# A change to a kernel

A Trainium2 kernel in raw Bass. Each change is traced through the code before it is run; then its result is given, and at the end why.

## The inputs

From the reference program:

~~~python
kernel_name = 'mk_decoder_postln_d1_seqx_r4_3ec612'
~~~

The reference program's inputs, by name, type and shape:

~~~text
x: float32 [8, 256, 256]
ctx_1024: float32 [8, 256, 256]
L0_attn_w_qkv: float32 [256, 768]
L0_attn_b_qkv: float32 [768]
L0_attn_w_proj: float32 [256, 256]
L0_attn_b_proj: float32 [256]
L0_xattn_Wq: float32 [256, 256]
L0_xattn_Wk: float32 [256, 256]
L0_xattn_Wv: float32 [256, 256]
L0_xattn_gru_wih: float32 [768, 256]
L0_xattn_gru_whh: float32 [768, 256]
L0_xattn_gru_bih: float32 [768]
L0_xattn_gru_bhh: float32 [768]
L0_xattn_slot_norm_w: float32 [256]
L0_xattn_input_norm_w: float32 [256]
L0_ffn_expert_sel: float32 [16, 256]
L0_ffn_keys: float32 [16, 256, 64]
L0_ffn_values: float32 [16, 64, 256]
L0_ffn_route_scale: float32 [1]
~~~

## The kernel

This version passes the check below. Parts that the changes do not touch are left out, as marked.

~~~python
from contextlib import ExitStack
import concourse.bass as bass
from concourse import mybir
F32, F32R, BF16 = mybir.dt.float32, mybir.dt.float32r, mybir.dt.bfloat16
ALU = mybir.AluOpType
ACT = mybir.ActivationFunctionType
AX = mybir.AxisListType
B, T, D = 8, 256, 256
P = 128
H, DH = 16, 16
NT = T // P
NC = D // P
# ... lines 13 to 27 left out
K_ROWS = 2 * 3 * DH
CROSS_LINKS = UNITS * 2 + 2 * 2
EXPERT_LINKS = 2 * 11
EXPERT_LINKS_BEFORE = 9
def due(per, i, k, back=0, step=1):
    return (i * per + (1 - back) * per + k) * step
def pair_of(quad, c):
    return 2 * (quad % 4) + c
def after(engine, signal, count):
    if count > 0:
        engine.wait_ge(signal, count)
def decoder_layer(nc, x, xT, ctx, w_qkv, w_proj, wq, wk, wv, wihT, whhT, eselT, keys, values, cols, lines, out):
    stack = ExitStack()
    with stack:
        def sb(name, shape, dt=F32, where=stack):
            return where.enter_context(nc.sbuf_tensor(name, shape, dt))
        def sem(name):
            return stack.enter_context(nc.semaphore(name))
        events = []
        passed = sem("passed")
        def event(name, per, step=1):
            events.append((sem(name), per * step))
            return events[-1][0]
        ident = sb("ident", [P, P])
        ident16 = sb("ident16", [P, P], BF16)
        mask16 = sb("mask16", [P, 4, P], BF16)
        mask32 = sb("mask32", [P, P])
        mean_col = sb("mean_col", [P, 1])
        half_neg = sb("half_neg", [P, 2])
        warm = sb("warm", [P, 1])
        qk_w_hl = sb("qk_w_hl", [P, 2, NC, D], F32R)
        v_w_hl = sb("v_w_hl", [P, 2, NC, G3], F32R)
        whhT_hl = sb("whhT_hl", [P, 2, NC, G3], F32R)
        eselT_hl = sb("eselT_hl", [P, 2, NC, NE], F32R)
        cols_sb = sb("cols_sb", [P, 21])
        lines_sb = sb("lines_sb", [P, 2, D])
        bq_col, bih_col, bhh_col = cols_sb[:, 0:4], cols_sb[:, 4:10], cols_sb[:, 10:16]
        slot_col, input_col, route_col = cols_sb[:, 16:18], cols_sb[:, 18:20], cols_sb[:, 20:21]
        bv_row, bp_row = lines_sb[:, 0, :], lines_sb[:, 1, :]
        brz_col = sb("brz_col", [P, 4])
        x1T = sb("x1T", [P, NC, B * T])
        s1 = ExitStack()
        sa = ExitStack()
        wqkv_hl = sb("wqkv_hl", [P, 2, 3, NC, D], F32R, where=sa)
        xT_in = sb("xT_in", [P, NC, 2 * T], where=sa)
        xT_hl = sb("xT_hl", [P, 2, NC, 2 * T], F32R, where=sa)
        q_hl = sb("q_hl", [P, 2, 2, NC, T], F32R, where=sa)
        k_hl = sb("k_hl", [P, 2, 2, NC, T], F32R, where=sa)
        sa.close()
        sx = ExitStack()
        hid_hl = sb("hid_hl", [P, 2, 2, NH, T], F32R, where=sx)
        hid = sb("hid", [P, HIDDEN, 2, T], where=sx)
        sx.close()
        vg_hl = sb("vg_hl", [P, 2, 2, 6, D], F32R)
        junk = sb("junk", [P, 2, NT, D])
        cT_hl = sb("cT_hl", [P, 2, NC, T], F32R)
        kT_hl = sb("kT_hl", [P, 2, 2, NC, T], F32R)
        c_in = sb("c_in", [P, 2, NT, D])
        c_ss = sb("c_ss", [P, 2, NT])
        c_ms = sb("c_ms", [P, 2, NT])
        c_rs = sb("c_rs", [P, 2, NT])
        c_now = sb("c_now", [P, 2, NT])
# ... lines 90 to 96 stand in the diff
        sy = ExitStack()
        x2f = sb("x2f", [P, 2, NT, D], where=sy)
        sy.close()
        sq = sb("sq", [P, NC, T])
        rs_bc = sb("rs_bc", [P, 2, T])
        attn = sb("attn", [P, 2, NT, T])
        attn_hl = sb("attn_hl", [P, 2, 2, NT, T], F32R)
        gate_r = sb("gate_r", [P, NC, T])
# ... lines 105 to 111 stand in the diff
        stats1 = sb("stats1", [P, NT, 6], where=s1)
        mv1 = sb("mv1", [P, 2, NT, 2], where=s1)
        std1 = sb("std1", [P, 2, 2, NT], where=s1)
        inv = sb("inv", [P, NT, H], where=s1)
        s0 = ExitStack()
        st_qkv = sb("st_qkv", [P, 3, NC, D], where=s0)
        st_proj = sb("st_proj", [P, NC, D], where=s0)
        st_wq = sb("st_wq", [P, NC, D], where=s0)
        st_wk = sb("st_wk", [P, NC, D], where=s0)
        st_hhT = sb("st_hhT", [P, NC, G3], where=s0)
        st_esel = sb("st_esel", [P, NC, NE], where=s0)
        sb("st_rest", [P, 2 * 2 * T - NC * NE], where=s0)
        st_wv = sb("st_wv", [P, NC, D], where=s0)
        s0.close()
        pT0 = sb("pT0", [P, 3, 4, T], where=s1)
        pT1 = sb("pT1", [P, 3, 4, P], where=s1)
        a_sb = sb("a_sb", [P, 2, 2 * T], where=s1)
        y_nat = sb("y_nat", [P, NT, D], where=s1)
        y_hl = sb("y_hl", [P, 2, NC, T], F32R, where=s1)
        su = ExitStack()
        spot = sb("spot", [P, 6, K_ROWS], F32R, where=su)
        spot_col = sb("spot_col", [P, 2, DH], where=su)
        su.close()
        u1 = sb("u1", [P, 2, NT, D], where=s1)
        s1.close()
        q_rows = nc.dram_tensor("q_rows", (B, 8, 48, NC * T), F32, kind="Internal").ap()
        k_rows = nc.dram_tensor("k_rows", (B, 8, 48, NC * T), F32, kind="Internal").ap()
        sk = ExitStack()
        st_keys = sb("st_keys", [P, NC, NE * EH], where=sk)
        st_values = sb("st_values", [P, NH, D], where=sk)
        sk.close()
        u3 = sb("u3", [P, NT, D])
        y_out = sb("y_out", [P, 2, NT, D])
        stats3 = sb("stats3", [P, NT, 6])
        mv3 = sb("mv3", [P, NT, 2])
        std3 = sb("std3", [P, 2, NT])
        logT = sb("logT", [NE, 2, T])
        x2T_hl = sb("x2T_hl", [P, 2, 2, NC, T], F32R)
        sv = ExitStack()
        spread32 = sb("spread32", [P, NH, P], where=sv)
        sv.close()
        values_hl = sb("values_hl", [P, 2, NH, D], F32R)
        x2 = sb("x2", [P, B * NT, D])
        keys_hl = sb("keys_hl", [P, 2, NC, NE * EH], F32R)
        prb = sb("prb", [P, NT, 24])
        prbx = sb("prbx", [P, NT, 24])
        top8 = sb("top8", [P, NT, 8])
        gate = sb("gate", [P, NT, NE])
        gsum = sb("gsum", [P, NT])
        ginv = sb("ginv", [P, NT])
        gateT_hl = sb("gateT_hl", [P, 2, T], F32R)
        spread = sb("spread", [P, NH, P], F32R)
        st = ExitStack()
        st_ihT = sb("st_ihT", [P, NC, G3], where=st)
        st.close()
        s2 = ExitStack()
        hidden = sb("hidden", [P, NC, T], where=s2)
        s_max = sb("s_max", [P, 2, NT], where=s2)
        s_sum = sb("s_sum", [P, 2, NT], where=s2)
        s_inv = sb("s_inv", [P, 2, NT], where=s2)
        tot = sb("tot", [P, T], where=s2)
        inv_tot = sb("inv_tot", [P, T], where=s2)
        cand = sb("cand", [P, NC, T], where=s2)
        diff = sb("diff", [P, NC, T], where=s2)
        stats2 = sb("stats2", [P, 2 * NT, 6], where=s2)
        mv2 = sb("mv2", [P, 2 * NT, 2], where=s2)
        std2 = sb("std2", [P, 2, 2, NT], where=s2)
        s2.close()
        bank = [stack.enter_context(nc.psum_tensor(f"bank{n}", [P, 512], F32)) for n in range(8)]
        def halves(b):
            return bank[b][:, :].rearrange("p (a n) -> p a n", a=2)
        w_in = [sem(f"w_in{n}") for n in range(9)]
        consts = sem("consts")
        prep_mm = sem("prep_mm")
        prep_act = sem("prep_act")
        prep_pool = sem("prep_pool")
        prep_dve = sem("prep_dve")
        ffn_in, ffn_hi, ffn_lo = sem("ffn_in"), sem("ffn_hi"), sem("ffn_lo")
        x_arr = [sem(f"x_arr{j}") for j in range(2)]
        xT_arr, xT_hi, xT_lo = sem("xT_arr"), sem("xT_hi"), sem("xT_lo")
        xr_ok = sem("xr_ok")
        q_mm, q_hi, q_lo = sem("q_mm"), sem("q_hi"), sem("q_lo")
        k_mm, k_hi, k_lo = sem("k_mm"), sem("k_hi"), sem("k_lo")
# ... lines 195 to 200 stand in the diff
        n_mm, max_ok = sem("n_mm"), sem("max_ok")
        neg_mm, neg_ok = sem("neg_mm"), sem("neg_ok")
        neg_in = [sem(f"neg_in{h}") for h in range(2)]
        t_mm, exp_ok, sel_ok, pv_mm = sem("t_mm"), sem("exp_ok"), sem("sel_ok"), sem("pv_mm")
        a_ok, yT_mm, inv_ok, yn_ok = sem("a_ok"), sem("yT_mm"), sem("inv_ok"), sem("yn_ok")
        y_mm, y_hi, y_lo = sem("y_mm"), sem("y_hi"), sem("y_lo")
        pr_mm, u1_ok = sem("pr_mm"), sem("u1_ok")
        ln1, var1, rstd1, x1_ok = sem("ln1"), sem("var1"), sem("rstd1"), sem("x1_ok")
        x1T_mm, x1T_ok = sem("x1T_mm"), sem("x1T_ok")
        c_arr = [event(f"c_arr{j}", 1, 16) for j in range(2)]
        c_sq, c_mean, c_rstd, c_kept = event("c_sq", 2), event("c_mean", 2), event("c_rstd", 2), event("c_kept", 1)
        cT_mm, cT_hi, cT_lo = event("cT_mm", 2), event("cT_hi", 2), event("cT_lo", 2)
        kT_mm, kT_hi, kT_lo = event("kT_mm", 2), event("kT_hi", 2), event("kT_lo", 2)
        vg_mm, vg_hi, vg_lo = event("vg_mm", 6), event("vg_hi", 6), event("vg_lo", 6)
        sl_ok, sl_hi, sl_lo = event("sl_ok", UNITS), event("sl_hi", UNITS), event("sl_lo", UNITS)
        sq_ok, sq_sum = event("sq_ok", UNITS), event("sq_sum", UNITS)
        ss_mm, ms_ok, rs_ok = event("ss_mm", UNITS), event("ms_ok", UNITS), event("rs_ok", UNITS)
        rb_mm, rb_ok = event("rb_mm", UNITS), event("rb_ok", UNITS)
        sc_mm, sc_ok = event("sc_mm", UNITS), event("sc_ok", UNITS)
        smax_ok, e_ok, z_ok = event("smax_ok", UNITS), event("e_ok", UNITS), event("z_ok", UNITS)
        si_ok, sh_ok = event("si_ok", UNITS), event("sh_ok", UNITS)
        tt_mm, tt_ok, it_ok = event("tt_mm", UNITS), event("tt_ok", UNITS), event("it_ok", UNITS)
        at_ok, at_hi, at_lo = event("at_ok", UNITS), event("at_hi", UNITS), event("at_lo", UNITS)
        r_mm, z_mm, hn_mm, xn_mm = (event(n, UNITS) for n in ("r_mm", "z_mm", "hn_mm", "xn_mm"))
        r_ok, zt_ok, g_ok, np_ok, n_ok, hb_ok = (event(n, UNITS) for n in ("r_ok", "zt_ok", "g_ok", "np_ok", "n_ok", "hb_ok"))
        uu_ok, uT_mm = event("uu_ok", 2), event("uT_mm", 2)
        var2, rstd2, x2_ok = event("var2", 2), event("rstd2", 2), event("x2_ok", 2)
        xf_ok = event("xf_ok", 2)
        tT_mm, tT_hi, tT_lo = event("tT_mm", 2), event("tT_hi", 2), event("tT_lo", 2)
        lg_mm, lg_ok, lT_mm, lx_ok = event("lg_mm", 2), event("lg_ok", 2), event("lT_mm", 2), event("lx_ok", 2)
        gt_ok, gT_mm, gT_hi, gT_lo = event("gt_ok", 2), event("gT_mm", 2), event("gT_hi", 2), event("gT_lo", 2)
        h_mm, h_relu, gb_mm = event("h_mm", 8), event("h_relu", 8), event("gb_mm", 8)
        h_ok, h_hi, h_lo = event("h_ok", 8), event("h_hi", 8), event("h_lo", 8)
        o_mm, u3_ok = event("o_mm", 2), event("u3_ok", 2)
        var3, rstd3, y_ok = event("var3", 2), event("rstd3", 2), event("y_ok", 2)
        stored = [event(f"stored{j}", 1, 16) for j in range(2)]
        cross_chain, expert_chain, last_chain = sem("cross_chain"), sem("expert_chain"), sem("last_chain")
        links = [0]
        def next_link():
            links[0] += 1
            return links[0]
        BESIDE = {(0, 0): [("neg", 4, 1), ("k", 2, 2)], (0, 1): [("k", 2, 3)], (1, 1): [("yT", 2, -1)],
                  (2, 0): [("neg", 4, 2), ("v", 2, 2)], (2, 1): [("y", 2, -1)],
                  (3, 0): [("x1T", 2, -2)], (3, 1): [("pr", 2, -1)],
                  (4, 0): [("neg", 4, 3), ("v", 2, 3)], (5, 1): [("yT", 2, 0)],
                  (6, 0): [("neg", 4, 4), ("q", 2, 4)], (6, 1): [("y", 2, 0)],
                  (7, 0): [("x1T", 2, -1), ("q", 2, 5)], (7, 1): [("pr", 2, 0)]}
        BOUNDS = {"neg": (0, 16), "k": (2, 8), "q": (2, 8), "v": (2, 8), "yT": (0, 8), "y": (0, 8), "pr": (0, 8), "x1T": (0, 8)}
        QUADS_AND_TAIL = range(-LEAD, QUADS + TAIL)
        FIRST_BESIDE = {(-4, 0): [("v", 0), ("v", 1)], (-1, 2): [("w", 0)], (0, 2): [("w", 1)], (1, 0): [("w", 2)],
                        (1, 2): [("w", 3)], (2, 2): [("w", 4)]}
        def beside(quad, third):
            period, place = divmod(quad, 8)
            work = list(FIRST_BESIDE.get((quad, third), ()))
            for name, per, first in BESIDE.get((place, third), ()):
                low, high = BOUNDS[name]
                if low <= per * period + first < high:
                    work.append((name, per * period + first))
            return work
        W_READ = (12, 13, 14, 15, 16)
# ... lines 261 to 319 left out
                              "h": (4 + n % 2, h_relu, 8), "gb": (6 + n % 2, h_ok, 8), "half": (2 + n, u3_ok, 2), "o": (2 + n, u3_ok, 2)}[name]
            jobs3.append(((name, n), b, signal, per, n + 1 + (per if (name, n) in AHEAD else 0)))
        def bank_free(jobs, i, key, final=False):
            at = [job[0] for job in jobs].index(key)
            b = jobs[at][1]
            before = [job for job in jobs[:at] if job[1] == b and not (final and job[4] > job[3])]
            last = [job for job in jobs if job[1] == b][-1]
            _, _, signal, per, k = before[-1] if before else last
            return b, signal, due(per, i, k, back=0 if before else 1)
        def split3(pe, dst, left, right, first, last):
            for n, (a, b) in enumerate(PASSES):
                mm = pe.matmul(dst, left(a), right(b), start=first and n == 0, stop=last and n == 2,
                               skip_group_check=True)
            return mm
        def transpose4(pe, b, src):
            for c in range(2):
                for t in range(2):
                    mm = pe.transpose(halves(b)[:, c, t * P:(t + 1) * P], src(t, c), ident[:, :])
            return mm
        VG_ROWS = (((0, 2, 0),), ((0, 1, 0), (1, 1, 1)), ((0, 2, 1),))
        def f32(ap):
            return ap.bitcast(F32)
        block = stack.enter_context(nc.Block())
        @block.sync
        def _(sp):
            def rows(w, n):
                return w.rearrange("(c p) n -> p c n", p=P)
            def load_x(n):
                after(sp, u1_ok, n - 1)
                sp.dma_start(x_in[:, n % 2, :, :], x[n, :, :].rearrange("(t p) d -> p t d", p=P)).then_inc(x_arr[n % 2], 16)
            def load_xT(pair):
                after(sp, xT_lo, 2 * pair)
                sp.dma_start(xT_in[:, :, :], rows(xT[pair, :, :], NC)).then_inc(xT_arr, 16)
            def rows_of(mem, n):
                return mem[n, :, :, :].rearrange("s (a d) w -> s d a w", a=3)
            def write_q(pair, b):
                sp.wait_ge(q_lo, 2 * pair + 2)
                dst = rows_of(q_rows, 2 * pair + b)
                hi = f32(q_hl[:, HI, b, :, :]).rearrange("p c t -> p (c t)")
                for part in range(2):
                    sp.dma_start(dst[:, :, part, :], hi).then_inc(rows_out[b], 16)
                sp.dma_start(dst[:, :, 2, :], f32(q_hl[:, LO, b, :, :]).rearrange("p c t -> p (c t)")).then_inc(rows_out[b], 16)
            def write_k(pair, b):
                sp.wait_ge(k_lo, 2 * pair + 2)
                dst = rows_of(k_rows, 2 * pair + b)
                hi = f32(k_hl[:, HI, b, :, :]).rearrange("p c t -> p (c t)")
                for part in range(0, 3, 2):
                    sp.dma_start(dst[:, :, part, :], hi).then_inc(rows_out[b], 16)
                sp.dma_start(dst[:, :, 1, :], f32(k_hl[:, LO, b, :, :]).rearrange("p c t -> p (c t)")).then_inc(rows_out[b], 16)
            def operands(n, half):
                sp.wait_ge(rows_out[n % 2], 16 * 6 * ((n + 1) // 2))
                after(sp, t_mm, 3 * (4 * (n - 2) + 2 * half + 2))
                pairs = slice(4 * half, 4 * half + 4)
                for e in range(2):
                    sp.dma_start(f32(q_op[48 * e:48 * e + 48, n % 2, e, pairs, :]).rearrange("p q t -> p (q t)"),
                                 q_rows[n, :, :, :].rearrange("(s e) r w -> e r s w", e=2)[e, :, 2 * half:2 * half + 2, :]
                                 ).then_inc(ops_in[n % 2][half], 16)
                sp.dma_start(f32(k_op[0:K_ROWS, n % 2, pairs, :]).rearrange("p q t -> p (q t)"),
                             k_rows[n, :, :, :].rearrange("(s e) r w -> (e r) s w", e=2)[:, 2 * half:2 * half + 2, :]
                             ).then_inc(ops_in[n % 2][half], 16)
# ... lines 380 to 385 stand in the diff
            sp.dma_start(cols_sb[:, :], cols).then_inc(w_in[0], 16)
            sp.dma_start(st_qkv[:, 0, :, :], rows(w_qkv[0, :, :], NC)).then_inc(w_in[1], 16)
            sp.dma_start(xT_in[:, :, 0:T], rows(xT[0, :, :], NC)[:, :, 0:T]).then_inc(xT_first[0], 16)
            sp.dma_start(st_qkv[:, 1, :, :], rows(w_qkv[1, :, :], NC)).then_inc(w_in[2], 16)
            sp.dma_start(xT_in[:, :, T:], rows(xT[0, :, :], NC)[:, :, T:]).then_inc(xT_first[1], 16)
            sp.dma_start(st_qkv[:, 2, :, :], rows(w_qkv[2, :, :], NC)).then_inc(w_in[3], 16)
            sp.dma_start(st_wk[:, :, :], rows(wk, NC)).then_inc(w_in[5], 16)
            sp.dma_start(st_wq[:, :, :], rows(wq, NC)).then_inc(w_in[5], 16)
            sp.dma_start(lines_sb[:, :, :], lines.rearrange("p (a n) -> p a n", a=2)).then_inc(w_in[4], 16)
            sp.dma_start(st_wv[:, :, :], rows(wv, NC)).then_inc(w_in[6], 16)
            sp.dma_start(st_ihT[:, :, :], rows(wihT, NC)).then_inc(w_in[6], 16)
            sp.dma_start(st_hhT[:, :, :], rows(whhT, NC)).then_inc(w_in[7], 16)
            sp.dma_start(st_proj[:, :, :], rows(w_proj, NC)).then_inc(w_in[8], 16)
            sp.dma_start(st_esel[:, :, :], rows(eselT, NC)).then_inc(w_in[8], 16)
            load_xT(1)
            write_q(0, 1)
            write_k(0, 1)
            load_x(0)
            load_x(1)
            for quad in QUADS_AND_TAIL:
                period, place = divmod(quad, 8)
                if 0 <= quad < QUADS - 8:
                    for signal, count in events[quad::QUADS - 8]:
                        sp.sem_inc(signal, count)
                if quad == QUADS - 10:
                    for j in range(2):
                        sp.dma_start(c_in[:, j, :, :], ctx[j, :, :].rearrange("(t p) d -> p t d", p=P)).then_inc(c_arr[j], 16)
                if place == 0:
                    if 1 <= 2 * period + 1 < B:
                        operands(2 * period + 1, 1)
                    if 1 <= period + 1 < PAIRS:
                        write_q(period + 1, 0)
                    if 2 <= 2 * period < B:
                        load_x(2 * period)
                elif place == 1 and 1 <= period + 1 < PAIRS:
                    write_k(period + 1, 0)
                elif place == 2 and 2 <= 2 * period + 2 < B:
                    operands(2 * period + 2, 0)
                    write_q(period + 1, 1)
                elif place == 3 and 1 <= period + 1 < PAIRS:
                    write_k(period + 1, 1)
                elif place == 4:
                    if 2 <= 2 * period + 2 < B:
                        operands(2 * period + 2, 1)
                    if 2 <= 2 * period + 1 < B:
                        load_x(2 * period + 1)
                elif place == 6:
                    if 1 <= 2 * period + 3 < B:
                        after(sp, consts, 14 if period == -1 else 0)
                        operands(2 * period + 3, 0)
                    if 2 <= period + 3 < PAIRS:
                        load_xT(period + 3)
                if quad % 2 == 0 and 0 <= quad // 2 + 1 < 2 * B:
                    maxima(quad // 2 + 1)
            sp.wait_ge(x1T_ok, B)
            def load_context(i):
                for j in range(2):
                    sp.wait_ge(cT_mm, due(2, i, j + 1, back=1))
                    sp.sem_inc(passed, 1)
                    sp.wait_ge(c_sq, due(2, i, j + 1, back=1))
                    sp.sem_inc(passed, 1)
                    sp.dma_start(c_in[:, j, :, :], ctx[i * 2 + j, :, :].rearrange("(t p) d -> p t d", p=P)).then_inc(c_arr[j], 16)
            sp.dma_start(st_keys[:, :, :], rows(keys, NC)).then_inc(ffn_in, 16)
            sp.dma_start(st_values[:, :, :], rows(values, NH)).then_inc(ffn_in, 16)
            with sp.Fori(1, PAIRS) as i:
                load_context(i)
            with sp.Fori(0, PAIRS) as i:
                for j in range(2):
                    sp.wait_ge(y_ok, due(2, i, j + 1))
                    sp.sem_inc(passed, 1)
                    sp.dma_start(out[i * 2 + j, :, :].rearrange("(t p) d -> p t d", p=P), y_out[:, j, :, :]).then_inc(stored[j], 16)
            for j in range(2):
                sp.wait_ge(stored[j], 16 * (PAIRS + 1))
        @block.gpsimd
        def _(pool):
            pool.memset(mean_col[:, :], 1.0 / D).then_inc(consts, 1)
            pool.memset(ident[:, :], 0.0).then_inc(consts, 1)
            pool.memset(mask32[:, :], 0.0).then_inc(consts, 1)
            pool.wait_ge(consts, 3)
            pool.affine_select(out=ident[:, :], in_=ident[:, :], compare_op=ALU.not_equal, fill=1.0,
                               base=0, pattern=[[-1, P]], channel_multiplier=1).then_inc(consts, 1)
            pool.affine_select(out=mask32[:, :], in_=mask32[:, :], compare_op=ALU.is_ge, fill=MASKED,
                               base=0, pattern=[[-1, P]], channel_multiplier=1).then_inc(consts, 1)
            pool.wait_ge(consts, 5)
            pool.tensor_copy(ident16[:, :], ident[:, :]).then_inc(consts, 1)
            for e in range(4):
                pool.tensor_copy(mask16[:, e, :], mask32[:, :]).then_inc(consts, 1)
            pool.memset(half_neg[:, :], -0.5).then_inc(consts, 1)
            pool.memset(f32(spot[:, :, :]), 0.0).then_inc(consts, 1)
            pool.wait_ge(consts, 12)
            pool.wait_ge(spot_in, 1)
            def rows_of_part(kind, e, part):
                at = 3 * DH * e + DH * part
                pool.tensor_copy(spot[:, kind, at:at + DH], spot_col[:, e, :]).then_inc(spot_ok, 1)
            for e in range(2):
                for part in range(2):
                    rows_of_part(e, e, part)
                rows_of_part(2 + e, e, 2)
                for part in range(0, 3, 2):
                    rows_of_part(4, e, part)
                rows_of_part(5, e, 1)
            pool.wait_ge(spot_ok, 12)
            for e in range(2):
# ... lines 489 to 499 stand in the diff
            def text_lo(piece):
                pool.wait_ge(xT_hi, piece + 1)
                pool.tensor_tensor(xT_hl[:, LO, piece % 2, :], xT_in[:, piece % 2, :], f32(xT_hl[:, HI, piece % 2, :]),
                                   ALU.subtract).then_inc(xT_lo, 1)
            def residual(n):
                pool.wait_ge(x_arr[n % 2], 16 * (n // 2 + 1))
                for t in range(NT):
                    r = pool.tensor_tensor(x_in[:, n % 2, t, :], x_in[:, n % 2, t, :], bp_row[:, :], ALU.add)
                r.then_inc(xr_ok, 1)
            def causal(tile, quad, third):
                pool.wait_ge(exp_ok, 3 * quad + third + 1)
                pool.affine_select(out=tile, in_=tile, compare_op=ALU.is_ge, fill=0.0, base=0,
                                   pattern=[[0, 4], [1, P]], channel_multiplier=-1).then_inc(sel_ok, 1)
            def inverse_std(n):
                pool.wait_ge(var1, n + 1)
                pool.tensor_tensor(std1[:, n % 2, 1, :], std1[:, n % 2, 0, :], half_neg[:, :], ALU.pow).then_inc(rstd1, 1)
            def context_scale(r):
                for j in range(2):
                    pool.wait_ge(c_mean, due(2, r, 2 + j + 1))
                    pool.tensor_tensor(c_rs[:, j, :], c_ms[:, j, :], half_neg[:, :], ALU.pow).then_inc(c_rstd, 1)
            def add_squares(i, u):
                pool.wait_ge(sq_ok, due(UNITS, i, u + 1))
                pool.tensor_tensor(sq[:, 0, :], sq[:, 0, :], sq[:, 1, :], ALU.add).then_inc(sq_sum, 1)
            def next_slots_lo(i, j):
                pool.wait_ge(sl_hi, due(UNITS, i, UNITS + j + 1))
                pool.tensor_tensor(slots_hl[:, j, LO, :, :], x1T[:, :, bass.ds((i + 1) * (2 * T) + j * T, T)],
                                   f32(slots_hl[:, j, HI, :, :]), ALU.subtract).then_inc(sl_lo, 1)
            def slot_norm(i, u):
                j = u % 2
                pool.wait_ge(ms_ok, due(UNITS, i, u + 1))
                pool.tensor_tensor(s_rs[:, j, :], s_ms[:, j, :], half_neg[:, :], ALU.pow).then_inc(rs_ok, 1)
            def attn_lo(i, u):
                j = u % 2
                pool.wait_ge(at_hi, due(UNITS, i, u + 1))
                pool.tensor_tensor(attn_hl[:, j, LO, :, :], attn[:, j, :, :],
                                   f32(attn_hl[:, j, HI, :, :]), ALU.subtract).then_inc(at_lo, 1)
            def first_context(quad):
                if quad == QUADS - 4:
                    context_scale(-1)
                elif quad == QUADS - 3:
                    next_slots_lo(-1, 0)
                elif quad == QUADS:
                    next_slots_lo(-1, 1)
                    add_squares(-1, UNITS)
                elif quad == QUADS + 1:
                    slot_norm(-1, UNITS)
                elif quad == QUADS + 2:
                    add_squares(-1, UNITS + 1)
                elif quad == QUADS + 4:
                    slot_norm(-1, UNITS + 1)
                elif quad == QUADS + 7:
                    attn_lo(-1, UNITS)
            pool.wait_ge(prep_act, 5)
            pool.tensor_tensor(wproj_hl[:, LO, :, :], st_proj[:, :, :], f32(wproj_hl[:, HI, :, :]), ALU.subtract).then_inc(prep_pool, 1)
            pool.wait_ge(w_in[4], 16)
            for quad in QUADS_AND_TAIL:
                period, place = divmod(quad, 8)
                if place == 5 and 1 <= period + 2 < PAIRS:
                    text_lo(2 * (period + 2))
                if place == 1 and 0 <= 2 * period - 2 < B:
# ... lines 560 to 574 left out
            pool.memset(spread32[:, :, :], 0.0).then_inc(consts, 1)
            pool.memset(f32(gateT_hl[:, :, :]), 0.0).then_inc(consts, 1)
            pool.memset(prb[:, :, NE:], -1.0).then_inc(consts, 1)
            pool.wait_ge(consts, 22)
            for n, off in enumerate((0, 32)):
                rows = spread32[off:off + 32, :, :].rearrange("p c (e m) -> p (c e) m", e=2)
                pool.affine_select(out=rows, in_=rows, compare_op=ALU.not_equal, fill=1.0, base=0,
                                   pattern=[[-1, NE], [0, EH]], channel_multiplier=1).then_inc(consts, 1)
            pool.wait_ge(consts, 24)
            pool.tensor_copy(spread[:, :, :], spread32[:, :, :]).then_inc(consts, 1)
# ... lines 585 to 629 left out
        def _(act):
            def copy(dst, src, **kw):
                return act.activation(dst, src, ACT.Copy, **kw)
            act.wait_ge(consts, 1)
            copy(warm[:, :], mean_col[:, :])
            def text_hi(piece):
                pair, c = divmod(piece, 2)
                act.wait_ge(xT_arr, 16 * pair)
                after(act, v_mm, 2 * pair)
                copy(xT_hl[:, HI, c, :], xT_in[:, c, :]).then_inc(xT_hi, 1)
            def operand_hi(n, mm, hl, bias, hi, b):
# ... lines 641 to 644 left out
                for batch in range(2):
                    after(act, rows_out[batch], 16 * 6 * (pair - 1 + batch))
# ... lines 647 to 651 left out
            def first_text_hi(batch):
                act.wait_ge(xT_first[batch], 16)
                copy(xT_hl[:, HI, :, batch * T:(batch + 1) * T], xT_in[:, :, batch * T:(batch + 1) * T]).then_inc(xT_hi, 1)
            def first_operand_hi(batch, mm, hl, bias, hi, b):
                act.wait_ge(mm, batch + 1)
                for c in range(NC):
                    r = act.activation(hl[:, HI, batch, c, :], halves(b)[:, c, :], ACT.Identity, bias=bias[:, c:c + 1])
                r.then_inc(hi, 1)
            def set_queries(s):
                for e in range(2):
                    act.wait_ge(set_mm, 3 * s + e + 1)
                    copy(q_op[0:K_ROWS, 0, e, 2 * s:2 * s + 2, :], halves(set_bank(s, e))[0:K_ROWS, :, :]).then_inc(set_q, 1)
            def maxima_out(hh):
                act.wait_ge(neg_mm, hh + 1)
                after(act, neg_in[hh % 2], 32 * (hh // 2))
                copy(negT[:, hh % 2, :], bank[BESIDE_BANK["neg", hh, 0]][0:8, 0:T]).then_inc(neg_ok, 1)
            def exps(quad, third):
                act.wait_ge(t_mm, 3 * quad + third + 1)
                after(act, pv_mm, quad - 2)
# ... lines 671 to 673 left out
            def heads_out(n, half):
                act.wait_ge(pv_mm, 4 * n + 2 * half + 2)
                after(act, yT_mm, 2 * n)
                copy(a_sb[:, half, :], bank[4 + half][:, :]).then_inc(a_ok, 1)
            def heads_hi(n):
                act.wait_ge(y_mm, n + 1)
                after(act, pr_mm, n)
# ... lines 681 to 741 left out
            def first_context(quad):
                if quad == QUADS - 7:
                    for batch in range(2):
                        act.wait_ge(rows_out[batch], 16 * 6 * (PAIRS - 1 + batch))
# ... lines 746 to 859 left out
            def cross(i, last=False):
# ... lines 861 to 884 left out
                for u in range(UNITS):
# ... lines 886 to 899 left out
                    if last and u < 4:
# ... lines 901 to 903 left out
                        act.wait_ge(consts, 25)
# ... lines 905 to 995 left out
        def _(dve):
# ... lines 997 to 1006 left out
            def first_text_lo(batch):
                dve.wait_ge(xT_hi, batch + 1)
                at = slice(batch * T, (batch + 1) * T)
                sub_hi(xT_hl[:, LO, :, at], xT_in[:, :, at], xT_hl[:, HI, :, at]).then_inc(xT_lo, 1)
            def first_operand_lo(batch, hl, bias, hi, lo, b):
                dve.wait_ge(hi, batch + 1)
                for c in range(NC):
                    r = dve.scalar_tensor_tensor(hl[:, LO, batch, c, :], halves(b)[:, c, :], bias[:, c:c + 1],
                                                 f32(hl[:, HI, batch, c, :]), ALU.add, ALU.subtract)
                r.then_inc(lo, 1)
            def set_keys(s):
                dve.wait_ge(set_mm, 3 * s + 3)
                dve.tensor_copy(k_op[0:K_ROWS, 0, 2 * s:2 * s + 2, :], halves(set_bank(s, 2))[0:K_ROWS, :, :]).then_inc(set_k, 1)
# ... lines 1020 to 1027 left out
            def values_out(n, b):
                dve.wait_ge(v_mm, n + 1)
                after(dve, pv_mm, 4 * (n - 2))
# ... lines 1031 to 1034 left out
            def maxima(quad, third):
                hh, s2 = quad // 2, quad % 2
                fill = 3 * quad + third
                dve.wait_ge(n_mm, fill + 1)
                after(dve, neg_mm, hh - 1)
                if third == 0:
                    dst = neg_max[:, hh % 2, 0, :].rearrange("p (e s c) -> p s c e", s=2, c=2)[:, s2, :, :]
                    src = bank[fill % 2][:, :].rearrange("p (c e n) -> p c e n", c=2, e=2)
                else:
                    dst = neg_max[:, hh % 2, 1, :].rearrange("p (e s c) -> p s c e", s=2, c=2)[:, s2, third - 1, :]
                    src = halves(fill % 2)
                dve.tensor_reduce(dst, src, AX.X, ALU.max, negate=True).then_inc(max_ok, 1)
            def inverse_sums(n):
                dve.wait_ge(yT_mm, 2 * n + 2)
                after(dve, yn_ok, 2 * n)
# ... lines 1050 to 1053 left out
            def heads(n, qt):
                dve.wait_ge(inv_ok, n + 1)
                after(dve, y_mm, n)
                dve.tensor_tensor(y_nat[:, qt, :].rearrange("p (h d) -> p h d", d=DH),
                                  bank[BESIDE_BANK["yT", n, qt]][:, :].rearrange("p (h w) -> p h w", w=2 * DH)[:, :, 0:DH],
                                  inv[:, qt, :].unsqueeze(2).to_broadcast([P, H, DH]), ALU.mult).then_inc(yn_ok, 1)
# ... lines 1060 to 1062 left out
            def residual(n):
                dve.wait_ge(pr_mm, n + 1)
                dve.wait_ge(xr_ok, n + 1)
                after(dve, x1T_mm, n - 1)
# ... lines 1067 to 1180 left out
            dve.wait_ge(consts, 5)
# ... lines 1182 to 1204 left out
            dve.wait_ge(consts, 19)
# ... lines 1206 to 1487 left out
                    expert_text_lo(i + 1, 1, 1)
                    route(i, i + 1, 0)
                    logits(i + 1, 1, 1)
                for j in range(2):
                    if j and not last:
                        gates_lo(i + 1, 0, 0)
                    dve.wait_ge(o_mm, due(2, i, j + 1))
                    dve.wait_ge(y_ok, due(2, i, 1 if j else 2, back=1 - j))
                    dve.tensor_tensor(u3[:, :, :], halves(2 + j), x2[:, bass.ds(i * (2 * NT) + j * NT, NT), :], ALU.add).then_inc(u3_ok, 1)
                    dve.wait_ge(u3_ok, due(2, i, j + 1))
                    dve.wait_ge(stored[j], due(1, i, 1, back=1, step=16))
                    moments(i, expert_chain, EXPERT_LINKS, lambda t: u3[:, t, :], stats3, mv3, std3, var3)
                    if j and not last:
                        route(i, i + 1, 1)
                    normal(i, lambda t: u3[:, t, :], mv3, std3, rstd3, j + 1, lambda t: y_out[:, j, t, :], y_ok)
                assert last or links[0] == 2 * EXPERT_LINKS_BEFORE + EXPERT_LINKS
            experts(0, False, True)
            with dve.Fori(1, PAIRS - 1) as i:
                experts(i, False)
            experts(PAIRS - 1, True)
        @block.tensor
        def _(pe):
            def project(b, n, pair, which):
                for c in range(NC):
                    mm = split3(pe, bank[b][:, :], lambda a: wqkv_hl[:, a, which, c, n * P:(n + 1) * P],
                                lambda a: xT_hl[:, a, c, :], c == 0, c == 1)
                return mm
            def values_of(b, n):
                j = n % 2
                for t in range(NT):
                    at = j * T + t * P
                    for c in range(NC):
                        mm = split3(pe, halves(b)[:, t, :], lambda a: xT_hl[:, a, c, at:at + P],
                                    lambda a: wqkv_hl[:, a, 2, c, :], c == 0, c == 1)
                mm.then_inc(v_mm, 1)
            def natural(quad, third):
                n, fill = quad // 4, 3 * quad + third
                b = fill % 2
                if third == 0 and n == 0:
                    pe.wait_ge(set_q, 2 * quad + 2)
                    pe.wait_ge(set_k, quad + 1)
                elif third == 0 and quad % 2 == 0:
                    pe.wait_ge(ops_in[n % 2][quad // 2 % 2], 16 * 3 * ((n + 1) // 2))
                after(pe, max_ok, fill - 1)
                if third == 0:
                    for c in range(2):
                        for e in range(2):
                            pe.matmul(bank[b][:, (2 * c + e) * P:(2 * c + e + 1) * P], q_op[0:K_ROWS, n % 2, e, pair_of(quad, c), 0:P],
                                      k_op[0:K_ROWS, n % 2, pair_of(quad, c), 0:P], start=c + e == 0, stop=False, skip_group_check=True)
                    mm = pe.matmul(bank[b][:, :].rearrange("p (h n) -> p h n", h=4), ident16[:, :], mask16[:, :, :],
                                   start=False, stop=True, skip_group_check=True)
                else:
                    c = third - 1
                    for e in range(2):
                        pe.matmul(halves(b)[:, e, :], q_op[0:K_ROWS, n % 2, e, pair_of(quad, c), P:],
                                  k_op[0:K_ROWS, n % 2, pair_of(quad, c), :], start=e == 0, stop=False, skip_group_check=True)
                    mm = pe.matmul(halves(b)[:, :, P:], ident16[:, :], mask16[:, 0:2, :], start=False, stop=True, skip_group_check=True)
                mm.then_inc(n_mm, 1)
            def turned(quad, third):
                n, fill = quad // 4, 3 * quad + third
                b = 2 + fill % 2
# ... lines 1549 to 1554 stand in the diff
                                   q_op[:, n % 2, :, pair_of(quad, third), :], start=True, stop=True)
                else:
                    for c in range(2):
                        mm = pe.matmul(halves(b)[:, c, :].rearrange("p (e n) -> p e n", e=2), k_op[:, n % 2, pair_of(quad, c), P:],
                                       q_op[:, n % 2, :, pair_of(quad, c), P:], start=c == 0, stop=c == 1, skip_group_check=True)
                mm.then_inc(t_mm, 1)
            def heads(quad):
                n, s = divmod(quad, 4)
                b = 4 + s // 2
                if s == 0:
                    pe.wait_ge(v_ok, n + 1)
                if s % 2 == 0:
                    after(pe, a_ok, 2 * (n - 1) + s // 2 + 1)
                pe.wait_ge(sel_ok, 2 * quad + 2)
                for t in range(NT):
                    for j in range(4):
                        mm = pe.matmul(halves(b)[32 * j:32 * j + 32, s % 2, t * P:], v_aug[:, n % 3, t, 4 * s + j, :],
                                       pT0[:, quad % 3, j, :] if t == 0 else pT1[:, quad % 3, j, :],
                                       start=s % 2 == 0 and t == 0, stop=s % 2 == 1 and t == 1, skip_group_check=True)
                mm.then_inc(pv_mm, 1)
            def bank_beside(name, n, part=0):
                if BESIDE_FREE[name, n, part] is not None:
                    pe.wait_ge(*BESIDE_FREE[name, n, part])
                return BESIDE_BANK[name, n, part]
            def work_beside(name, n):
                if name == "neg":
                    b = bank_beside(name, n)
                    pe.wait_ge(max_ok, 6 * n + 6)
                    for qt in range(NT):
                        mm = pe.transpose(bank[b][0:8, qt * P:(qt + 1) * P], neg_max[:, n % 2, qt, :], ident[:, :])
                    mm.then_inc(neg_mm, 1)
                elif name in ("q", "k"):
                    b = bank_beside(name, n)
                    pe.wait_ge(xT_lo, 2 * (n // 2) + 2)
                    project(b, n % 2, n // 2, 0 if name == "q" else 1).then_inc(q_mm if name == "q" else k_mm, 1)
                elif name == "v":
                    values_of(bank_beside(name, n), n)
                elif name == "w":
                    context_weights(n, bank_beside(name, n))
                elif name == "yT":
                    pe.wait_ge(a_ok, 2 * n + 2)
                    for qt in range(NT):
                        b = bank_beside(name, n, qt)
                        for s in range(4):
                            mm = pe.transpose(bank[b][:, s * P:(s + 1) * P], a_sb[:, s // 2, s % 2 * T + qt * P:s % 2 * T + (qt + 1) * P],
                                              ident[:, :])
                        mm.then_inc(yT_mm, 1)
                elif name == "y":
                    b = bank_beside(name, n)
                    pe.wait_ge(yn_ok, 2 * n + 2)
                    transpose4(pe, b, lambda t, c: y_nat[:, t, c * P:(c + 1) * P]).then_inc(y_mm, 1)
                elif name == "pr":
                    b = bank_beside(name, n)
                    pe.wait_ge(y_lo, n + 1)
                    for t in range(NT):
                        for c in range(NC):
                            mm = split3(pe, halves(b)[:, t, :], lambda a: y_hl[:, a, c, t * P:(t + 1) * P],
                                        lambda a: wproj_hl[:, a, c, :], c == 0, c == 1)
                    mm.then_inc(pr_mm, 1)
                else:
                    b = bank_beside(name, n)
# ... lines 1616 to 1718 left out
            def project_first(b, batch, which):
                for m in range(NC):
                    for c in range(NC):
                        mm = split3(pe, halves(b)[:, m, :], lambda a: wqkv_hl[:, a, which, c, m * P:(m + 1) * P],
                                    lambda a: xT_hl[:, a, c, batch * T:(batch + 1) * T], c == 0, c == 1)
                mm.then_inc((q_mm, k_mm)[which], 1)
            def set_rows(s):
# ... lines 1726 to 1729 left out
                for use in range(3):
# ... lines 1731 to 1740 left out
                    pe.matmul(bank[b][0:K_ROWS, :], spot[rows, high, :], hl[rows, HI, 0, :, :], start=True, stop=False)
                    pe.matmul(bank[b][0:K_ROWS, :], spot[rows, low, :], hl[rows, LO, 0, :, :], start=False, stop=True
# ... lines 1743 to 1769 left out
            pe.wait_ge(consts, 19)
# ... lines 1771 to 1805 left out
            def cross(i, last=False):
# ... lines 1807 to 1831 left out
                for u in range(UNITS):
# ... lines 1833 to 1844 left out
                    if u == 4 and last:
                        pe.wait_ge(consts, 25)
# ... lines 1847 to 1966 left out
~~~

## The check

Each version is built for the chip and then run in the instruction-level simulator with its race detector on. The run must end, and the outputs must be finite and agree with the reference within bounds. A version can fail by a data race, a semaphore race, a deadlock, NaN or inf, wrong values, a read of memory that it has not written, or a refusal by the build. The simulator fills memory that was never written with NaN and refuses most reads of bytes that still belong to an earlier tile. The race detector takes semaphore waits and drains, with what follows from them, as order. Queue order serves between TensorE's matmuls and transposes, except in the row-tile case below; on another engine it does not order a compute instruction's write after an earlier compute instruction's read, whatever the distance. It also counts as data races, when nothing orders them, two engines on one PSUM bank and 32-partition quadrant, reads included; two matmuls from different row tiles of one tiling mode into one bank and quadrant; and two Pool instructions in which different Q7 cores both read or both write the same 16 partitions, the cores being counted from each operand's start partition. A wait on an engine's compute instruction covers its earlier compute instructions. Most reads of SBUF or PSUM bytes last written under another tensor's name are refused, padding included.

## Change 1, to the kernel above

~~~diff
--- before.py
+++ after.py
@@ -90,7 +90,7 @@
         s_ms = sb("s_ms", [P, 2, NT])
         s_rs = sb("s_rs", [P, 2, NT])
         sq_op = ExitStack()
-        q_op = sb("q_op", [K_ROWS + 1, 2, 2, H // 2, T], F32R, where=sq_op)
+        q_op = sb("q_op", [P, 2, 2, H // 2, T], F32R, where=sq_op)
         sq_op.close()
         slots = sb("slots", [P, 2, NC, T])
         slots_hl = sb("slots_hl", [P, 2, 2, NC, T], F32R)
@@ -105,7 +105,7 @@
         gate_z = sb("gate_z", [P, NC, T])
         wproj_hl = sb("wproj_hl", [P, 2, NC, D], F32R, where=s1)
         x_in = sb("x_in", [P, 2, NT, D], where=s1)
-        k_op = sb("k_op", [K_ROWS + 1, 2, H // 2, T], F32R, where=s1)
+        k_op = sb("k_op", [P, 2, H // 2, T], F32R, where=s1)
         v_aug = sb("v_aug", [P, 3, NT, H, 2 * DH], where=s1)
         neg_max = sb("neg_max", [P, 2, NT, 8], where=s1)
         negT = sb("negT", [8, 2, T], F32R, where=s1)
@@ -195,6 +195,7 @@
         v_mm, v_ok = sem("v_mm"), sem("v_ok")
         xT_first = [sem(f"xT_first{b}") for b in range(2)]
         spot_in, spot_ok = sem("spot_in"), sem("spot_ok")
+        rows_ok = sem("rows_ok")
         set_mm, set_q, set_k = sem("set_mm"), sem("set_q"), sem("set_k")
         rows_out = [sem(f"rows_out{b}") for b in range(2)]
         ops_in = [[sem(f"ops_in{b}{h}") for h in range(2)] for b in range(2)]
@@ -380,6 +381,7 @@
             def maxima(hh):
                 n, half = hh // 2, hh % 2
                 sp.wait_ge(neg_ok, hh + 1)
+                after(sp, rows_ok, 2 if hh == 0 else 0)
                 for e in range(2):
                     sp.dma_start(f32(q_op[K_ROWS:K_ROWS + 1, n % 2, e, 4 * half:4 * half + 4, :]),
                                  f32(negT[4 * e:4 * e + 4, hh % 2, :])).then_inc(neg_in[hh % 2], 16)
@@ -489,11 +491,14 @@
                 pool.memset(f32(q_op[:, 1, e, :, :]), 0.0).then_inc(consts, 1)
             pool.wait_ge(consts, 14)
             for batch in range(2):
-                pool.memset(f32(k_op[K_ROWS:K_ROWS + 1, batch, :, :]), 1.0).then_inc(consts, 1)
+                pool.memset(f32(k_op[K_ROWS:, batch, :, :]), 1.0).then_inc(consts, 1)
             pool.wait_ge(consts, 16)
             for batch in range(3):
                 pool.memset(v_aug[:, batch, :, :, :], 1.0).then_inc(consts, 1)
             pool.wait_ge(consts, 19)
+            for e in range(2):
+                pool.memset(f32(q_op[K_ROWS:, 0, e, :, :]), 0.0).then_inc(rows_ok, 1)
+            pool.wait_ge(rows_ok, 2)
             def rstd(i, var, ev, std, k, slot):
                 pool.wait_ge(var, due(2, i, k))
                 pool.tensor_tensor(std[:, 1, :], std[:, 0, :], half_neg[:, :], ALU.pow).then_inc(ev, 1)
@@ -1549,6 +1554,7 @@
                 if third == 0 and quad % 2 == 0:
                     hh = quad // 2
                     pe.wait_ge(neg_in[hh % 2], 32 * (hh // 2 + 1))
+                    after(pe, rows_ok, 2 if hh == 0 else 0)
                 after(pe, exp_ok, fill - 1)
                 if third < 2:
                     mm = pe.matmul(halves(b), k_op[:, n % 2, pair_of(quad, third), 0:P],
~~~

### Trace

1. The diff, hunk by hunk.
   - `q_op` goes from 97 to 128 partitions, free shape unchanged.
   - `k_op` does the same.
   - A new semaphore `rows_ok` is added.
   - `maxima(0)` on SP waits for `rows_ok` 2.
   - The Pool memset of 1.0 now covers `k_op[96:128]`. Two new memsets put zero in `q_op[96:128, 0, e]`, each adding 1 to `rows_ok`, followed by a Pool wait for 2.
   - `turned` waits for `rows_ok` 2 when hh is 0. Its matmuls read `k_op[:, ...]` and `q_op[:, ...]`, so their contraction grows from 97 to 128.

2. Space and overlays. `q_op` takes 2*2*8*256*4 = 32768 bytes per partition before and after, and `k_op` takes 16384. The tile is charged on all partitions whatever its row count, so no address moves. Do the new rows 97..127 fall on live data? Below `q_op`, the `sa` group is 12288+4096+8192+8192+8192 = 40960 bytes. From the same base, `vg_hl`, `junk`, `cT_hl`, `kT_hl` and `c_in` fill 24576+4096+4096+8192+4096 = 45056, so `q_op` begins beyond `sa`. Above it, `slots`, `slots_hl` and the others are [P, ...] tensors that already shared bytes with rows 0..96. They come into use near the end (`next_slots_lo(-1, 0)` at QUADS-3), when buffer 0 is past its last batch. The matmul whose completion frees rows 0..96 is also the one that reads rows 97..127. The staging tensors of `s0` are allocated after `k_op` inside `s1`, so they do not cover it.

3. Who writes every byte that `turned` now reads? In `k_op`, rows 0..95 come from `set_keys` or `operands`. Rows 96..127 of both buffers come from the memsets that bring consts to 15 and 16. TensorE has `pe.wait_ge(consts, 19)`. In `q_op` buffer 1, `pool.memset(f32(q_op[:, 1, e, :, :]), 0.0)` now spans 128 rows, at consts 13 and 14, covered by the same wait. In `q_op` buffer 0, rows 0..95 come from `set_queries` or `operands`, and rows 96..127 from the new memsets. Row 96 is then replaced by the DMA from `negT`. Every byte has a writer under its own name.

4. Values. Rows 97..127 contribute 1.0 * 0 = 0, and row 96 contributes 1.0 times the negated maximum, as before. `operands` writes `q_op[48 * e:48 * e + 48]`, that is 0..95, and `k_op[0:K_ROWS]`, so the padding survives batches 1..7. In `maxima`, only row 96 is written. For n=6, buffer 0 therefore still holds zeros in 97..127. The sum is unchanged.

5. Does the zeroing of row 96 race with the DMA into it? For hh=0, SP holds `after(sp, rows_ok, 2 ...)` before the first `dma_start`. hh=1 also targets buffer 0, has no wait of its own, but is issued later by SP, which has already passed 2. hh=2 targets buffer 1; SP passed consts 14 at quad -2 before `operands(1, 0)`. All are ordered.

6. Does TensorE read before the zeros land? `turned(0, 0)` has hh=0 and waits for `neg_in` 32 and `rows_ok` 2. Quad 2 has hh=1 and count 0, but follows on the same engine. `natural` reads only `[0:K_ROWS]`, disjoint from the memset. ScalarE's `set_queries` also writes only rows 0..95, so it does not touch the Pool's rows.

7. Q7 cores. Counted from the start partition, the memsets at 96 use cores 0 and 1, while those at 0 use cores 6 and 7 for rows 96..127. Do two such meet unordered? `wait_ge(consts, 14)` separates `q_op` buffer 1 from `k_op`, 16 separates `k_op` from `v_aug`, 19 separates `v_aug` from the new pair, and `wait_ge(rows_ok, 2)` separates the pair from what follows. The two new memsets use equal core numbering and disjoint bytes. This meets the Trainium skill's GPSIMD warning that consecutive Pool instructions are no barrier.

8. Hang or semaphore race? `rows_ok` receives exactly two increments, and all three waits ask for 2. Pool reaches the memsets after consts 19 without needing `maxima`. TensorE needs consts 19 already, and SP's `neg_ok` wait depends on TensorE, so no new cycle forms. The printed semaphores total about 151.

9. Legality. A Pool memset in SBUF on 32 partitions from 96 fits the memory. K=128 is the array height, the moving operand is 2*256 = 512 columns, and the output is one bank. K=97 already occupied all four row groups, so the row tile does not change and no new row-tile clash in banks 2 and 3 arises. The `f32` view for memset into F32R is the form already used there.

10. Weighing up. No fault was found. The riskiest access is the zeroing of `q_op` row 96 in buffer 0 against the DMA of the maxima, closed by `after(sp, rows_ok, 2 if hh == 0 else 0)`. The TensorE read of the padding is closed by its own `rows_ok` wait. Omitted lines could touch these names, but nothing printed suggests it. The forecast is a pass.

Verdict before the run: it passes the check (chance of passing: 92 in 100).

### Result

The version passed the check.

## Why change 1 passed

A near version failed with a data race:

~~~text
RaceCondition: Serialization hazard (Pool instruction with Q7 core 0 writing SBUF partitions 96-111 then Pool instruction with Q7 core 6 writing SBUF partitions 96-111): the earlier instruction is Pool instruction #38 and engine Pool is only synchronized with Pool instructions through #36 when the current instruction issues; two Q7 cores both reading, or both writing, the same 16 SBUF partitions at the same time can corrupt data and hang the Pool engine (seen on trn2 hardware). Make the Pool engine wait for the earlier instruction's completion before it issues the current one.
Earlier instruction:
[cut]
~~~

From that version to this one:

~~~diff
--- before.py
+++ after.py
@@ -499,4 +499,5 @@
             for e in range(2):
                 pool.memset(f32(q_op[K_ROWS:, 0, e, :, :]), 0.0).then_inc(rows_ok, 1)
+            pool.wait_ge(rows_ok, 2)
             def rstd(i, var, ev, std, k, slot):
                 pool.wait_ge(var, due(2, i, k))
~~~

The riskiest point is the pair `pool.memset(f32(q_op[K_ROWS:, 0, e, :, :]), 0.0)`. These operands start at partition 96, so Q7 core 0 writes partitions 96-111. A Pool instruction whose operand starts at 0 writes the same partitions with core 6.

The near version lacks only `pool.wait_ge(rows_ok, 2)`. Its message names core 0 writing 96-111, then core 6 writing 96-111, with Pool synchronized only through #36 against the earlier #38. The earlier instruction is likely the second new memset. The later one is likely the start-0 subtraction into `wproj_hl[:, LO, :, :]`, the first Pool compute instruction printed after the pair. Its `pool.wait_ge(prep_act, 5)` evidently did not cover the memsets. The bytes differ, so only the cores clash.

The deciding rule is the message's: the Pool engine must wait for completion. The skill page on GPSIMD agrees that consecutive Pool instructions are no barrier.

The data are sound too. Rows 97 to 127 add 1.0 * 0, and row 96 is zeroed before the DMA of the maxima by `after(sp, rows_ok, 2 if hh == 0 else 0)`. TensorE has its own `rows_ok` wait in `turned`. The simulator pass covers this version; a chip run was not run.

The trace in hindsight. The forecast was right. Step 7 decided it: it counted cores from each start partition, found 6 and 7 for operands at 0 against 0 and 1 for those at 96, and named `wait_ge(rows_ok, 2)` as what "separates the pair from what follows". The near run confirms that this line is needed. The sums in step 2, 40960 and 45056 bytes, recount correctly, as do consts 13 to 19 and the two `rows_ok` increments. Step 8's "about 151" semaphores recounts to 152 printed, within its wording. Step 10 named the DMA into row 96 as riskiest; that order is closed as it says. The pass settles its doubt about left-out lines in the simulator.

To carry over. When a Pool instruction is added whose operand starts at a partition other than its neighbours', count the Q7 cores from each start and, where different cores both read or both write the same 16 partitions, find a completion wait or an explicit drain between the two, whether the other instruction comes before or after it, even if the bytes are disjoint.
